# A change to a kernel

A Trainium2 kernel in raw Bass. Each change is traced through the code before it is run; then its result is given, and at the end why.

## The inputs

From the reference program:

~~~python
kernel_name = 'mk_recurrent_d2_jaxref_r4_9887a3'
~~~

The reference program's inputs, by name, type and shape:

~~~text
L0_attn_hidden_states: float32 [8, 1024, 256]
L0_attn_W_xz: float32 [256, 512]
L0_attn_W_dt: float32 [256, 256]
L0_attn_b_dt: float32 [256]
L0_attn_A_log: float32 [256, 16]
L0_attn_W_B: float32 [256, 16]
L0_attn_W_C: float32 [256, 16]
L0_attn_D_skip: float32 [256]
L0_attn_W_out: float32 [256, 256]
L0_attn_v_th: float32 [256]
L0_ffn_kernel: bfloat16 [256, 256]
L0_ffn_input_scale: float32 [1]
L0_ffn_kernel_scale: float32 [1]
L0_ffn_bias: bfloat16 [256]
L1_attn_Wq: float32 [128, 256]
L1_attn_bq: float32 [128]
L1_attn_Wk: float32 [128, 256]
L1_attn_bk: float32 [128]
L1_attn_Wv: float32 [128, 256]
L1_attn_bv: float32 [128]
L1_attn_Wa: float32 [1, 256]
L1_attn_ba: float32 [1]
L1_attn_Wb: float32 [1, 256]
L1_attn_bb: float32 [1]
L1_attn_Wg: float32 [128, 256]
L1_attn_bg: float32 [128]
L1_attn_Wo: float32 [256, 128]
L1_attn_bo: float32 [256]
L1_ffn_q_w: float32 [256, 256]
L1_ffn_q_b: float32 [256]
L1_ffn_k_w: float32 [256, 128]
L1_ffn_k_b: float32 [128]
L1_ffn_v_w: float32 [256, 128]
L1_ffn_v_b: float32 [128]
L1_ffn_o_w: float32 [256, 256]
L1_ffn_o_b: float32 [256]
L1_ffn_router_w: float32 [256, 8]
L1_ffn_router_b: float32 [8]
L1_ffn_w1: float32 [8, 256, 512]
L1_ffn_b1: float32 [8, 512]
L1_ffn_w2: float32 [8, 512, 256]
L1_ffn_b2: float32 [8, 256]
~~~

## The kernel

This version passes the check below. Parts that the changes do not touch are left out, as marked.

~~~python
from contextlib import ExitStack
import numpy as np
import concourse.bass as bass
from concourse import mybir
F32 = mybir.dt.float32
F32R = mybir.dt.float32r
BF16 = mybir.dt.bfloat16
I32 = mybir.dt.int32
U32 = mybir.dt.uint32
ALU = mybir.AluOpType
ACT = mybir.ActivationFunctionType
AX = mybir.AxisListType
B, T, D = 8, 1024, 256
N = B * T
P = 128
H = D // P
S = 16
TILE = 512
SUB = TILE // P
NT = N // TILE
NP = N // P
C = 128
NH, HD = 16, 8
E, FF = 8, 512
EPS = 1e-5
FP8_MAX_TIE = 464.0
LOG_A, LOG_G, BETA, EXP_G, NEG_EXP_G, TO_END_BETA, EXP_END = range(7)
NDEC = 7
SCRATCH = {
    "dec": ([P, NP, 7], "float32"),
    "xn0": ([N, D], "float32"), "x_t": ([H, P, N], "float32"), "z_t": ([H, P, N], "float32"),
    "dt_t": ([H, P, N], "float32"), "u_t": ([H, P, N], "float32"), "xq_t": ([H, P, N], "bfloat16"),
    "bc": ([2 * S, N], "float32"), "y_t": ([H, P, N], "float32"), "xmax": ([P, NP], "float32"),
    "x1": ([N, D], "float32"), "moments1": ([P, 2, NP], "float32"),
    "qd": ([N, C], "float32"), "kd": ([N, C], "float32"), "vd": ([N, C], "float32"),
    "ab": ([P, NP, 2], "float32"), "gate_t": ([C, N], "float32"),
# ... lines 37 to 43 stand in the diff
    def __init__(self, sem, per):
        self.sem, self.per, self.base, self.n = sem, per, 0, 0
    def begin(self, i):
        self.base, self.n = i * self.per, 0
    def end(self):
        assert self.n == self.per, (self.n, self.per)
    def link(self, eng, ins):
        self.mark(ins)
        self.wait(eng)
    def mark(self, ins):
        self.n += 1
        ins.then_inc(self.sem, 1)
    def wait(self, eng):
        eng.wait_ge(self.sem, self.base + self.n)
def pairs(eng, count):
    with eng.Fori(0, count // 2) as turn:
        for par in range(2):
            yield turn * 2 + par, par
def one_ahead(eng, step, count=NT):
    with eng.Fori(0, count // 2 - 1) as turn:
        for par in range(2):
            step(turn * 2 + par, par, True)
    step(count - 2, 0, True)
    step(count - 1, 1, False)
def well_ahead(eng, step, count=NT):
    with eng.Fori(0, count // 2 - 2) as turn:
# ... lines 70 to 73 left out
class Memory:
# ... lines 75 to 77 left out
    def settle(self, eng):
        eng.sem_inc(self.settled, 1)
    def sb(self, name, shape, dt=F32):
        return self.ctx.enter_context(self.nc.sbuf_tensor(f"{self.phase}_{name}", shape, dt))
    def ps(self, name, shape, dt=F32):
        return self.ctx.enter_context(self.nc.psum_tensor(f"{self.phase}_{name}", shape, dt))
    def sem(self, name):
        return self.nc.alloc_semaphore(name=f"{self.phase}_{name}")
# ... lines 86 to 89 left out
def spread(ap, n):
    return ap.rearrange("(a n) -> a n", a=1).to_broadcast([P, n])
# ... lines 92 to 96 left out
def ssm_inputs(nc, A):
    with ExitStack() as ctx:
        m = Memory(nc, ctx, "si")
        two = range(2)
        wxz, wdt, wbc = m.sb("wxz", [P, H, 2 * D]), m.sb("wdt", [P, H, D]), m.sb("wbc", [P, H, 2 * S])
        bdt, sin, rsin = m.sb("bdt", [P, H]), m.sb("sin", [P, 1]), m.sb("rsin", [P, 1])
        ident = m.sb("ident", [P, P])
        x, xn = ([m.sb(f"{n}{k}", [P, SUB, D]) for k in two] for n in ("x", "xn"))
# ... lines 105 to 143 left out
        with nc.Block() as block:
            @block.sync
            def _(sp):
                def load(i, par):
                    sp.dma_start(x[par][:], x_in[i, :, :, :]).then_inc(x_loaded[par], 16)
                def store(i, par, ready, name, buf, sems):
                    sp.wait_ge(ready, i + 1)
                    m.settle(sp)
                    sp.dma_start(tile(name, i), buf[par][:]).then_inc(sems[par], 16)
                def rows_out(i, par, then_load):
                    sp.wait_ge(xn_ready, i + 1)
                    m.settle(sp)
# ... lines 156 to 158 left out
                def step(i, par):
# ... lines 160 to 164 left out
                    m.settle(sp)
# ... lines 166 to 189 left out
            def _(pool):
# ... lines 191 to 193 left out
                def deviation(i):
                    pool.wait_ge(var_ready, i + 1)
                    pool.wait_ge(xn_ready, i)
                    m.settle(pool)
# ... lines 198 to 212 left out
            def _(dve):
                def variance(i, par):
# ... lines 215 to 218 left out
                    m.settle(dve)
# ... lines 220 to 272 left out
                dve.reciprocal(rsin[:], sin[:]).then_inc(rsin_ready, 1)
# ... lines 274 to 310 left out
            def _(pe):
# ... lines 312 to 324 left out
                def step(i, par):
# ... lines 326 to 337 left out
                    for h in range(H):
                        last = project(psZ[:, h, :], [wxz[:, k, D + h * P:D + (h + 1) * P] for k in range(H)], xnT)
# ... lines 340 to 351 left out
def ssm_scan(nc, A):
# ... lines 353 to 358 left out
    with ExitStack() as ctx:
        m = Memory(nc, ctx, "sc")
        two, three = range(2), range(3)
# ... lines 362 to 394 left out
        with nc.Block() as block:
            @block.sync
            def _(sp):
# ... lines 398 to 407 left out
                def c_load(b, n):
                    row = A["bc"].rearrange("r (b a t) -> b r a t", a=1, t=T)[b, S + n, :, :]
                    sp.dma_start(c_row[n % ROWS][:], row.to_broadcast([P, T])).then_inc(c_loaded[n % ROWS], 16)
                def row_load(b, d):
                    row = A["bc"].rearrange("r (b a t) -> b r a t", a=1, t=T)[b, MIXED[d], :, :]
                    sp.dma_start(b_row[d % 2][:], row.to_broadcast([P, T])).then_inc(row_loaded[d % 2], 16)
                def store(b, h):
                    sp.wait_ge(y_ready, b * H + (h + 1))
                    m.settle(sp)
                    sp.dma_start(unit("y_t", b, h), y[h][:]).then_inc(y_st, 16)
                def batch(b, k, place):
                    for n in range(S):
# ... lines 420 to 427 left out
                        if n + ROWS < S or place < 3:
                            sp.wait_ge(prod_ready, done)
                            m.settle(sp)
# ... lines 431 to 466 left out
            def _(act):
                def turned(b, k, h):
# ... lines 469 to 477 left out
                def batch(b, k, place):
                    for n in range(S):
                        for h in two:
# ... lines 481 to 484 left out
                            if own in (TURN + 2, TURN + 3) and place < 3:
                                turned(b + 1, 1 - k, own - (TURN + 2))
# ... lines 487 to 501 left out
                turned(0, 0, 0)
# ... lines 503 to 505 left out
                turned(0, 0, 1)
# ... lines 507 to 609 left out
def ssm_output(nc, A):
    with ExitStack() as ctx:
        m = Memory(nc, ctx, "so")
        wout, kern, kq = m.sb("wout", [P, H, D]), m.sb("kern", [P, H, D], BF16), m.sb("kq", [P, H, D], BF16)
        kv, ke, kr = m.sb("kv", [P, H, D]), m.sb("ke", [P, H, D]), m.sb("kr", [P, H, D])
        vth, vbias = m.sb("vth", [P, H]), m.sb("vbias", [P, H])
        bias = m.sb("bias", [P, D], BF16)
        scales, rscale, both = m.sb("scales", [P, 2]), m.sb("rscale", [P, 2]), m.sb("both", [P, 1])
        xmax, per_tok, bad = m.sb("xmax", [P, NP]), m.sb("per_tok", [P, NP]), m.sb("bad", [P, NP])
        two, SETS = range(2), 4
        y, z, xq = ([m.sb(f"{n}{k}", [P, H, TILE], t) for k in range(SETS)] for n, t in (("y", F32), ("z", F32), ("xq", BF16)))
        x, xn = ([m.sb(f"{n}{k}", [P, SUB, D]) for k in two] for n in ("x", "xn"))
        spike, open_, a = ([m.sb(f"{n}{k}", [P, H, TILE]) for k in two] for n in ("spike", "open", "a"))
        ysp, zsp = m.sb("ysp", [P, H, TILE]), m.sb("zsp", [P, H, TILE])
        g1, grec = ([m.sb(f"{n}{k}", [P, SUB, D], BF16) for k in two] for n in ("g1_", "grec"))
        g0, gs, gden, g = (m.sb(n, [P, SUB, D], BF16) for n in ("g0", "gs", "gden", "g"))
        glog, sg = m.sb("glog", [P, SUB, D]), m.sb("sg", [P, SUB, D])
        s, x1 = ([m.sb(f"{n}{k}", [P, SUB, D]) for k in two] for n in ("s", "x1"))
        psO, psG = ([m.ps(f"{n}{k}", [P, SUB, D]) for k in two] for n in ("psO", "psG"))
# ... lines 629 to 638 left out
        def rows(name, i):
# ... lines 640 to 652 left out
        with nc.Block() as block:
            @block.sync
            def _(sp):
# ... lines 656 to 658 left out
                sp.dma_start(bias[:], spread(A["bias"], D)).then_inc(weights, 16)
# ... lines 660 to 666 left out
                def load_x(i, par):
                    sp.dma_start(x[par][:], rows("x", i)).then_inc(x_loaded[par], 16)
                    sp.dma_start(xn[par][:], rows("xn0", i)).then_inc(x_loaded[par], 16)
                def store(i, par):
                    sp.wait_ge(x1_ready, i + 1)
                    m.settle(sp)
                    sp.dma_start(rows("x1", i), x1[par][:]).then_inc(x1_st[par], 16)
                def step(i, k):
# ... lines 675 to 678 left out
                    if not known(i) or i + SETS < NT:
                        sp.wait_ge(a_ready, i + 1)
                        sp.wait_ge(g_psum, i + 1)
                        m.settle(sp)
# ... lines 683 to 756 left out
            def _(dve):
# ... lines 758 to 760 left out
                own.link(dve, dve.reciprocal(rscale[:], scales[:]))
# ... lines 762 to 839 left out
        self.sem, self.names, self.at = sem, names, 0
# ... lines 841 to 848 left out
def over_chunks(ap, n=SUB):
    return ap.rearrange("p (a d) -> p a d", a=1).to_broadcast([P, n, ap.shape[-1]])
def delta_inputs(nc, A):
    WIDE = 2 * C + 2
    with ExitStack() as ctx:
        m = Memory(nc, ctx, "di")
        two = range(2)
# ... lines 856 to 861 left out
        x, xn = ([m.sb(f"{n}{k}", [P, SUB, D]) for k in two] for n in ("x", "xn"))
# ... lines 863 to 877 left out
        turned, x_head, x_rest = m.sem("turned"), m.sem("x_head"), m.sem("x_rest")
# ... lines 879 to 881 left out
        PART_DMAS, WEIGHTS = 2 * (NH // 4), 14
        def rows(name, i):
# ... lines 884 to 902 left out
        with nc.Block() as block:
            @block.sync
            def _(sp):
                def load(i, par):
                    sp.dma_start(x[par][:], rows("x1", i)).then_inc(loaded[par], 16)
                def step(i, par, b):
                    if has(i, 3):
                        sp.wait_ge(xn_ready, SUB * i + 2 * SUB)
                        m.settle(sp)
                        load(i + 3, 1 - par)
                    sp.wait_ge(f_ready, 3 * i + 1)
                    m.settle(sp)
                    sp.dma_start(A["gate_t"].rearrange("c (i t) -> i c t", t=TILE)[i, :, :], gate[par][:]).then_inc(gate_st[par], 16)
                    sp.wait_ge(tok_ready, SUB * i + SUB)
                    m.settle(sp)
                    sp.dma_start(rows("qd", i), tok[par][:, :, 0, 0:C]).then_inc(tok_st[par], 16)
                    sp.dma_start(rows("vd", i), tok[par][:, :, 1, 0:C]).then_inc(tok_st[par], 16)
                    sp.dma_start(rows("vf", i), tok[par][:, :, 1, C:2 * C]).then_inc(tok_st[par], 16)
# ... lines 921 to 923 left out
                    m.settle(sp)
                    for n, name in enumerate(("qs", "ks")):
                        for j in range(NH // 4):
# ... lines 927 to 929 left out
                    m.settle(sp)
                    sp.dma_start(rows("kd", i), khat[par][:]).then_inc(khat_st[par], 16)
# ... lines 932 to 949 left out
                m.settle(sp)
# ... lines 951 to 955 left out
                for sems, n in ((tok_st, 4), (khat_st, 1), (gate_st, 1), (part_st, PART_DMAS)):
                    for k in two:
                        sp.wait_ge(sems[k], 16 * n * NT // 2)
                        m.settle(sp)
            @block.gpsimd
            def _(pool):
# ... lines 962 to 964 left out
                def deviation(i):
                    pool.wait_ge(var_ready, SUB * i + SUB)
                    later(pool, xn_ready, SUB * i)
                    m.settle(pool)
# ... lines 969 to 971 left out
                def norm(i):
# ... lines 973 to 976 left out
                    m.settle(pool)
# ... lines 978 to 989 left out
            def _(act):
# ... lines 991 to 995 left out
                def head(i, par):
                    act.wait_ge(turned, i + 1)
# ... lines 998 to 1008 left out
                def step(i, par, b):
# ... lines 1010 to 1014 left out
                    act.activation(qk[:, 0, :], psF[1][:], ACT.Identity, bias=fqs[:, 0:1], scale=float(HD) ** -0.5).then_inc(f_ready, 1)
# ... lines 1016 to 1026 left out
            def _(pe):
                pe.wait_ge(ident_made, 2)
                def turn(i, par):
# ... lines 1030 to 1034 left out
                    last.then_inc(turned, 1)
# ... lines 1036 to 1066 left out
            def _(dve):
                dve.memset(wraw[:, :, 1, 2 * C:WIDE], 0.0).then_inc(padded, 1)
                dve.memset(btok[:, 1, 2 * C:WIDE], 0.0).then_inc(padded, 1)
                def variance(i, par):
# ... lines 1071 to 1075 left out
                    m.settle(dve)
                    for s in range(SUB):
                        dve.bn_aggr(mv[:, s, :], stats[:, s, :]).then_inc(var_ready, 1)
                def normalise(i, par):
                    dve.wait_ge(rstd_ready, i + 1)
                    later(dve, turned, i - 1)
# ... lines 1082 to 1117 left out
                dve.tensor_scalar(fqs[:], fqb[:], float(HD) ** -0.5, None, ALU.mult).then_inc(fqs_ready, 1)
# ... lines 1119 to 1125 left out
def delta_invert(nc, A):
    with ExitStack() as ctx:
# ... lines 1128 to 1133 left out
        mag, soft, la, be = (m.sb(n, [P, NP]) for n in ("mag", "soft", "la", "be"))
# ... lines 1135 to 1137 left out
        two = range(2)
# ... lines 1139 to 1168 left out
        def stored(eng, sem, t, per=1):
            if not isinstance(t, int) or t:
                eng.wait_ge(sem, t * (16 * per))
        def rows(name, i):
# ... lines 1173 to 1175 left out
        with nc.Block() as block:
            @block.sync
            def _(sp):
                sp.dma_start(ab[:], A["ab"]).then_inc(ab_in, 16)
                def load(t):
                    for par in two:
                        last_turn(pe_f[par], sp, t, "qgT")
                        m.settle(sp)
                        i = t * 2 + par
                        sp.dma_start(kd[par][:], rows("kd", i)).then_inc(loaded[par], 16)
                        sp.dma_start(qd[par][:], rows("qd", i)).then_inc(loaded[par], 16)
                def front_out(t):
                    for par in two:
                        for at, stage, name, buf in ((dve_f, "kt", "kt", kt), (act_f, "qt", "qt", qt), (pool_f, "dm", "dm", dm),
                                                     (act_f, "qgt", "qgt", qgt)):
                            at[par].wait(sp, t, stage)
                            m.settle(sp)
                            sp.dma_start(mats(name, t * 2 + par), buf[par][:]).then_inc(front_st[par], 16)
                def inverse_out(t):
                    for par in two:
                        dve_d[par].wait(sp, t, "y2")
                        m.settle(sp)
# ... lines 1198 to 1213 left out
            def _(pool):
# ... lines 1215 to 1240 left out
                m.settle(pool)
# ... lines 1242 to 1338 left out
            def _(pe):
# ... lines 1340 to 1348 left out
                def turned(dst, src):
# ... lines 1350 to 1352 left out
                def turned_k(t):
                    for par in two:
# ... lines 1355 to 1357 left out
                        pe_f[par].done(turned(psF[par], kd[par]), "kT")
                def turned_q(t):
                    for par in two:
                        dve_f[par].wait(pe, t, "kt")
                        pe_f[par].done(turned(psF[par], qd[par]), "qT")
# ... lines 1363 to 1372 left out
                def turned_qg(t):
                    for par in two:
                        act_f[par].wait(pe, t, "qg")
                        dve_f[par].wait(pe, t, "nf")
                        pe_f[par].done(turned(psF[par], qg[par]), "qgT")
                def turned_n(t):
                    for par in two:
                        act_f[par].wait(pe, t, "qgt")
                        pe_f[par].done(turned(psF[par], nf[par]), "nT")
                def level(t, l):
                    cur = (l + 1) % 2
                    for par in two:
# ... lines 1385 to 1387 left out
                        pe_d[par].done(turned(ps[par][1], X[par][cur]), f"xt{l}")
# ... lines 1389 to 1445 left out
            def _(dve):
# ... lines 1447 to 1455 left out
                dve.reciprocal(dec[:, :, BETA], be[:]).then_inc(pre_dve, 1)
# ... lines 1457 to 1543 left out
def delta_chunks(nc, A):
# ... lines 1545 to 1547 left out
    with ExitStack() as ctx:
        m = Memory(nc, ctx, "dc")
        W = [P, SUB, P]
        dec, wo, bo = m.sb("dec", [P, NP, NDEC]), m.sb("wo", [P, D]), m.sb("bo", [P, D])
# ... lines 1552 to 1556 left out
        out = [m.sb(f"out{k}", [P, SUB, D]) for k in range(2)]
        psK, psW, psWT, psA, psS, psO = (m.ps(n, W) for n in ("psK", "psW", "psWT", "psA", "psS", "psO"))
        psOut = m.ps("psOut", [P, SUB, D])
# ... lines 1560 to 1566 left out
        def before(at, eng, turn, q, name, steps=1):
# ... lines 1568 to 1578 left out
        def place(name, c, g):
            if name == "gate":
                return A["gate_t"].rearrange("f (b c t) -> c f b t", b=B, t=P)[c, :, g * SUB:(g + 1) * SUB, :]
            if name in ("kd", "vd", "s1"):
                return A[name].rearrange("(b c p) d -> c p b d", b=B, p=P)[c, :, g * SUB:(g + 1) * SUB, :]
            return A[name].rearrange("(b c) p d -> c p b d", b=B)[c, :, g * SUB:(g + 1) * SUB, :]
        with nc.Block() as block:
            @block.sync
            def _(sp):
                sp.dma_start(dec[:], A["dec"]).then_inc(weights, 16)
                sp.dma_start(wo[:], A["w_o"]).then_inc(weights, 16)
                sp.dma_start(bo[:], spread(A["b_o"], D)).then_inc(weights, 16)
                with sp.Fori(0, TURNS) as turn:
                    for q in range(Q):
                        dve_at[q].wait_before(sp, turn)
                        m.settle(sp)
                        pe_at[q].wait_before(sp, turn)
                        m.settle(sp)
                        for n in names:
                            sp.dma_start(buf[n][q][:], place(n, turn * 2 + q // G, q % G)).then_inc(loaded[q], 16)
                for q in range(Q):
                    sp.wait_ge(out_st[q], 16 * TURNS)
                    m.settle(sp)
            @block.gpsimd
            def _(pool):
                for t_ in state + stateT:
                    pool.memset(t_[:], 0.0).then_inc(zeroed, 1)
                with pool.Fori(0, TURNS) as turn:
                    for q in range(Q):
                        dve_at[q].wait(pool, turn, "out")
                        m.settle(pool)
                        pool.dma_start(place("s1", turn * 2 + q // G, q % G), out[q % 2][:]).then_inc(out_st[q], 16)
# ... lines 1611 to 1719 left out
def attention(nc, A):
    QUAD = 4
    ROWS = 3 * HD
    GROUP = P // 2
    MAXROW = GROUP - 2
    NQ = NH // QUAD
# ... lines 1726 to 1742 left out
    with ExitStack() as ctx:
# ... lines 1744 to 1746 left out
        vraw = [m.sb(f"vraw{j}", [P, KC, QUAD * HD]) for j in range(NQ)]
# ... lines 1748 to 1770 left out
        with nc.Block() as block:
            @block.sync
            def _(sp):
                def load(b, j):
                    for name, buf, both, one in (("qs", q4, 0, 2 * HD), ("ks", k4, HD, 0)):
                        src = A[name][b, j, :, :, :].rearrange("k (r h) t -> h (k r) t", h=QUAD)
                        for h in range(QUAD):
                            sp.dma_start(rows_of(buf[j], h, both, 2 * HD).bitcast(F32), src[h, :, :]).then_inc(loaded[j], 16)
                            sp.dma_start(rows_of(buf[j], h, one, HD).bitcast(F32), src[h, 0:HD, :]).then_inc(loaded[j], 16)
                    src = A["vf"].rearrange("(b c p) n -> b p c n", b=B, p=P)[b, :, :, j * QUAD * HD:(j + 1) * QUAD * HD]
                    sp.dma_start(vraw[j][:], src).then_inc(loaded[j], 16)
                def maxima_rows(u, j, b):
                    sp.wait_ge(act_done, u * NE + (turn_entry + 2 - NE) if not isinstance(u, int) or u else 1)
                    m.settle(sp)
# ... lines 1785 to 1787 left out
                def store(u, j, b, half):
                    sp.wait_ge(sums_ready, u * NHALF + (half + 2))
                    m.settle(sp)
                    for h in range(QUAD):
                        dst = A["ao"].rearrange("h q (b s t) -> b h s q t", b=B, t=TILE)[b, j * QUAD + h, half, :, :]
                        sp.dma_start(dst, sums[half][32 * h:32 * h + 2 * HD, :]).then_inc(sums_st[half], 16)
                for j in range(NQ):
                    sp.wait_ge(ready_made, 2 * j + 3)
                    m.settle(sp)
# ... lines 1797 to 1816 left out
                for half in range(NHALF):
                    sp.wait_ge(sums_st[half], UNITS * QUAD * 16 + 16)
                    m.settle(sp)
            @block.gpsimd
            def _(pool):
# ... lines 1822 to 1826 left out
                for j in range(NQ):
                    pool.memset(v4[j][:], 0.0).then_inc(v_ready, 1)
                    pool.wait_ge(v_ready, 2 * j + 1)
                    pool.memset(v4[j][:, :, :, HD:2 * HD], 1.0).then_inc(v_ready, 1)
                    pool.wait_ge(v_ready, 2 * j + 2)
                def spread_values(b, j):
                    pool.wait_ge(loaded[j], b * 16 * LOADS + 16 * LOADS)
                    m.settle(pool)
                    pool.tensor_copy(v4[j][:, :, :, 0:HD], vraw[j][:].rearrange("p c (h r) -> p c h r", r=HD)).then_inc(v_ready, 1)
# ... lines 1836 to 1847 left out
            def _(pe):
# ... lines 1849 to 1883 left out
                def values(u, j, g):
                    half, c = g // KC, g % KC
                    pe.wait_ge(act_done, u * NE + (at_slot[4 * g + 3] + 2))
                    if c == 0:
                        pe.wait_ge(sums_ready, u * NHALF + (half + 1))
                    if g == 0:
                        pe.wait_ge(v_ready, u + (2 * NQ + 1))
                    for n, h in enumerate(KEYED):
                        last = pe.matmul(psV[32 * h:32 * h + 32, :], v4[j][:, c, h, :], probs[:, slot(j, at_slot[4 * g + n]), :],
                                         start=(c == 0), stop=(c == KC - 1))
                    last.then_inc(summed, 1)
# ... lines 1895 to 1922 left out
                def sequence(b, final):
                    for j in range(NQ):
                        u = b * NQ + j
                        last_unit = final and j == NQ - 1
                        for s, at, over in steps():
# ... lines 1928 to 1934 left out
                            if s % 2:
                                values(u, j, s // 2 - 1)
# ... lines 1937 to 1939 left out
            def _(act):
# ... lines 1941 to 1943 left out
                def turned(u, e):
# ... lines 1945 to 1957 left out
                def sequence(b, final):
                    for j in range(NQ):
                        u = b * NQ + j
                        for e in range(OPEN, NE):
                            if e == MIDDLE:
                                collect(u, 0)
                            if e == turn_entry:
                                turned(u, e)
# ... lines 1966 to 1994 left out
                    top_at.done(dve.tensor_copy(split2[:, 0, :, :].bitcast(F32R), top[j % 2][:]), "head")
                    top_at.wait(dve, u, "head")
                    top_at.done(dve.tensor_tensor(split2[:, 1, :, :], top[j % 2][:], split2[:, 0, :, :], ALU.subtract), "rest")
                def unit(u, j):
                    for t in range(MT):
                        maximum(u, j, t)
                    minus_max(u, j)
                dve.wait_ge(ready_made, 2 * NQ + 2)
                for u in range(UNITS):
                    unit(u, u % NQ)
FT = FF // P
TILES = 2 * N // TILE + E - 1
CB, NB = T // P, T // TILE
def products(pe, out, parts, start, stop):
    for n, (a, b) in enumerate(parts):
        last = pe.matmul(out, a, b, start=start and n == 0, stop=stop and n == len(parts) - 1)
    return last
def route(nc, A, K):
    with ExitStack() as ctx:
        m = Memory(nc, ctx, "er")
        two = range(2)
        wo, rw, rb = m.sb("wo", [P, D]), m.sb("rw", [P, H, E]), m.sb("rb", [P, E])
        ob, b1 = m.sb("ob", [P, H]), m.sb("b1", [P, E, FT])
        ident, before, ones = m.sb("ident", [P, P]), m.sb("before", [P, P]), m.sb("ones", [P, P])
        number, tilenum = m.sb("number", [P, E]), m.sb("tilenum", [P, TILES])
        resets = m.sb("resets", [P, E, CB])
# ... lines 2021 to 2027 stand in the diff
        top = m.sb("top", [P, NP, E])
        index, indexf = m.sb("index", R, U32), m.sb("indexf", R)
        mx, total, norm = m.sb("mx", [P, CB]), m.sb("total", [P, CB]), m.sb("norm", [P, NP])
        chunk, upto = m.sb("chunk", [P, E, CB]), m.sb("upto", [P, E, CB])
        spot = m.sb("spot", [P, 2, CB])
        first, taken = m.sb("first", [P, E]), m.sb("taken", [P, E])
        count, tiles_of, until = m.sb("count", [P, E], I32), m.sb("tiles_of", [P, E]), m.sb("until", [P, E])
        allone = m.sb("allone", [P, E])
        passed, behind = m.sb("passed", [P, TILES, E]), m.sb("behind", [P, TILES, E])
        which, start = m.sb("which", [P, TILES]), m.sb("start", [P, TILES])
        psT, psW = [m.ps(f"psT{k}", [P, SUB, P]) for k in two], [m.ps(f"psW{k}", [P, FF]) for k in two]
        psL, psB, psA = [m.ps(f"psL{k}", [P, TILE]) for k in two], m.ps("psB", [P, TILE]), m.ps("psA", [P, 4, P])
        weights, late, consts = m.sem("weights"), m.sem("late"), m.sem("consts")
# ... lines 2041 to 2051 stand in the diff
        sums = psB[:, 0:E * FT].rearrange("p (e f) -> p e f", f=FT)
        logits = [psL[k][:, 0:CB * E].rearrange("p (c e) -> p c e", e=E) for k in two]
        rank = [psA[:, 3, k * CB * E:(k + 1) * CB * E] for k in two]
        def flat(ap):
            return ap.rearrange("p a b -> p (a b)")
        def per_chunk(ap):
            return ap.rearrange("p (c a) -> p c a", a=1).to_broadcast(R)
        def per_expert(ap, n=CB):
            return ap.rearrange("p (a e) -> p a e", a=1).to_broadcast([P, n, E])
# ... lines 2061 to 2083 stand in the diff
            def _(pool):
                identity(nc, pool, ident, consts)
                pool.memset(ones[:], 1.0).then_inc(consts, 1)
                pool.wait_ge(consts, 3)
                pool.affine_select(out=before[:], in_=ones[:], compare_op=ALU.is_gt, fill=0.0, base=0,
                                   pattern=[[1, P]], channel_multiplier=-1).then_inc(consts, 1)
                pool.iota(number[:], pattern=[[1, E]], base=0, channel_multiplier=0,
                          allow_small_or_imprecise_dtypes=True).then_inc(consts, 1)
                pool.iota(tilenum[:], pattern=[[1, TILES]], base=0, channel_multiplier=0,
                          allow_small_or_imprecise_dtypes=True).then_inc(consts, 1)
                pool.memset(resets[:], 1.0).then_inc(consts, 1)
                pool.memset(allone[:], 1.0).then_inc(consts, 1)
                pool.wait_ge(consts, 8)
                pool.memset(resets[:, :, 0:1], 0.0).then_inc(consts, 1)
                pool.iota(first[:], pattern=[[N, E]], base=0, channel_multiplier=0,
                          allow_small_or_imprecise_dtypes=True).then_inc(consts, 1)
                pool.memset(rows[:, :, P:P + 4], 0.0).then_inc(named, 1)
                pool.wait_ge(named, 1)
                pool.iota(rows[:, :, P:P + 1].rearrange("p c a -> p (c a)"), pattern=[[P, NP]], base=1, channel_multiplier=1,
                          allow_small_or_imprecise_dtypes=True).then_inc(named, 1)
                pool.wait_ge(named, 2)
                for b in range(B):
                    pool.wait_ge(spots_ready, b + 1)
                    pool.wait_ge(rows_ready, (b + 1) * NB)
                    m.settle(pool)
                    for c in range(b * CB, (b + 1) * CB):
                        for k in two:
                            pool.indirect_dma_start(
                                out=A["xs"], out_offset=bass.IndirectOffsetOnAxis(ap=K.spot[:, k, c:c + 1], axis=0),
                                in_=rows[:, c, :], in_offset=None).then_inc(scattered, 16)
                pool.wait_ge(scattered, 2 * NP * 16)
            @block.scalar
            def _(act):
                def tile(i):
                    act.wait_ge(turned, i + 1)
                    act.activation(rows[:, i * SUB:(i + 1) * SUB, 0:P], psT[i % 2][:], ACT.Copy).then_inc(rows_ready, 1)
                def fold(e):
                    act.wait_ge(folded, e + 1)
                    act.activation(K.w1[0][:, e, :], psW[e % 2][:], ACT.Copy).then_inc(head1, 1)
                    act.wait_ge(raw_loaded[e % 2], 32 * (e // 2 + 1))
                    act.activation(flat(K.w2[0][:, e, :, :]), flat(raw2[e % 2][:]), ACT.Copy).then_inc(head2, 1)
# ... lines 2125 to 2140 left out
            def _(pe):
# ... lines 2142 to 2153 left out
                def tile(i):
                    b, t = i // NB, i % NB
                    pe.wait_ge(aon_ready, i + 1)
                    if i >= 2:
                        pe.wait_ge(rows_ready, i - 1)
                    if t == 0 and b >= 2:
                        pe.wait_ge(lg_made, b - 1)
                    for s in range(SUB):
                        pe.transpose(psT[i % 2][:, s, :], aon[i % 2][:, s * P:(s + 1) * P], ident[:])
                    for s in range(SUB):
                        last = pe.matmul(logits[b % 2][:, t * SUB + s, :], aon[i % 2][:, s * P:(s + 1) * P], wr[:], start=True, stop=True)
                    last.then_inc(turned, 1)
                def fold(e):
                    pe.wait_ge(raw_loaded[e % 2], 32 * (e // 2 + 1))
                    if e >= 2:
                        pe.wait_ge(rest1, e - 1)
                    for h in range(H):
                        last = pe.matmul(psW[e % 2][:], foT[:, h, :], raw1[e % 2][:, h, :], start=(h == 0), stop=(h == H - 1))
                    for f in range(FT):
                        for h in range(H):
                            last = pe.matmul(sums[:, e, f:f + 1], raw1[e % 2][:, h, f * P:(f + 1) * P], ob[:, h:h + 1],
                                             start=(h == 0), stop=(h == H - 1))
                    last.then_inc(folded, 1)
                def ranks(b):
                    pe.wait_ge(mask_ready, b + 1)
                    pe.matmul(rank[0], before[:], flat(mask[:]), start=True, stop=True)
                    pe.matmul(rank[1], ones[:], flat(mask[:]), start=True, stop=True).then_inc(ranked, 1)
                pe.wait_ge(act_wr, 1)
                pe.wait_ge(bias_made, 1)
                for b in range(B):
                    tile(b * NB)
                    tile(b * NB + 1)
                    fold(b)
                    if b:
                        ranks(b - 1)
                ranks(B - 1)
            @block.vector
            def _(dve):
# ... lines 2192 to 2197 stand in the diff
                for h in range(H):
                    dve.tensor_scalar(obw[:, h, :], ones[:], ob[:, h:h + 1], None, ALU.mult).then_inc(obw_made, 1)
                dve.wait_ge(act_wr, 1)
                dve.tensor_tensor(bias[:], psA[:, 2, E:2 * E], rb[:], ALU.add).then_inc(bias_made, 1)
# ... lines 2202 to 2213 stand in the diff
                    dve.wait_ge(head2, e + 1)
                    dve.tensor_tensor(flat(K.w2[1][:, e, :, :]), flat(raw2[e % 2][:]),
                                      flat(K.w2[0][:, e, :, :]).bitcast(F32), ALU.subtract).then_inc(rest2, 1)
                def choose(b):
                    cs = slice(b * CB, (b + 1) * CB)
                    dve.wait_ge(turned, (b + 1) * NB)
                    dve.wait_ge(bias_made, 1)
                    dve.tensor_tensor(lg[:], logits[b % 2], per_expert(bias[:]), ALU.add).then_inc(lg_made, 1)
                    dve.wait_ge(lg_made, b + 1)
                    then(dve.tensor_reduce(mx[:], lg[:], AX.X, ALU.max))
                    dve.tensor_tensor(lg[:], lg[:], per_chunk(mx[:]), ALU.subtract).then_inc(sub_ready, 1)
                    dve.wait_ge(ex_ready, b + 1)
                    then(dve.tensor_reduce(total[:], ex[:], AX.X, ALU.add))
                    then(dve.reciprocal(total[:], total[:]))
                    then(dve.tensor_tensor(lg[:], ex[:], per_chunk(total[:]), ALU.mult))
                    for c in range(CB):
                        step.mark(dve.max(top[:, b * CB + c, :], lg[:, c, :]))
                    step.wait(dve)
                    for c in range(CB):
                        step.mark(dve.max_index(index[:, c, :], top[:, b * CB + c, :], lg[:, c, :]))
                    step.wait(dve)
                    then(dve.tensor_copy(indexf[:], index[:]))
                    chosen = lambda k: indexf[:, :, k:k + 1].to_broadcast(R)
                    step.mark(dve.tensor_tensor(pick0[:], per_expert(number[:]), chosen(0), ALU.is_equal))
                    then(dve.tensor_tensor(pick1[:], per_expert(number[:]), chosen(1), ALU.is_equal))
                    dve.tensor_tensor(mask[:], pick0[:], pick1[:], ALU.add).then_inc(mask_ready, 1)
                    step.mark(dve.tensor_copy(rows[:, cs, P + 1:P + 2], indexf[:, :, 0:1]))
# ... lines 2241 to 2266 left out
                dve.wait_ge(folded, E)
                dve.tensor_tensor(K.b1[:], psB[:, 0:E * FT], flat(b1[:]), ALU.add).then_inc(biased, 1)
                then(dve.tensor_scalar(taken[:], number[:], float(N), None, ALU.mult))
# ... lines 2270 to 2275 left out
                then(dve.tensor_tensor(passed[:], tilenum[:].rearrange("p (i a) -> p i a", a=1).to_broadcast([P, TILES, E]),
# ... lines 2277 to 2281 left out
                then(dve.scalar_tensor_tensor(out=start[:], in0=which[:], scalar=float(N // TILE), in1=start[:],
# ... lines 2283 to 2288 left out
                then(dve.reciprocal(norm[:], norm[:]))
# ... lines 2290 to 2292 left out
def compute(nc, A, K):
    with ExitStack() as ctx:
        m = Memory(nc, ctx, "ex")
        two = range(2)
        x, y = [m.sb(f"x{k}", [P, SUB, P + 4]) for k in two], [m.sb(f"y{k}", [P, SUB, D]) for k in two]
# ... lines 2298 to 2305 left out
        psY = [m.ps(f"psY{k}", [P, 2, D]) for k in two]
        made = m.sem("made")
        x_loaded, y_st = [m.sem(f"x_loaded{k}") for k in two], [m.sem(f"y_st{k}") for k in two]
        turned, x_head, x_rest = m.sem("turned"), m.sem("x_head"), m.sem("x_rest")
# ... lines 2310 to 2327 left out
        with nc.Block() as block:
            @block.sync
            def _(sp):
                def load(i, par):
                    later(sp, turned, i - 1)
                    later(sp, named, i - 1)
                    m.settle(sp)
# ... lines 2335 to 2344 left out
            def _(pool):
                def store(i, par):
                    pool.wait_ge(slot_ready, i + 1)
                    for half in two:
                        pool.wait_ge(y_ready, 2 * i + half + 1)
                        m.settle(pool)
# ... lines 2351 to 2355 left out
                for k in two:
                    pool.iota(spare[k][:], pattern=[[P, SUB]], base=1 + 2 * N + k * TILE, channel_multiplier=1,
# ... lines 2358 to 2362 left out
            def _(act):
                def expert(i):
                    return act.value_load(K.tile_expert[0:1, bass.ds(i, 1)], min_val=0, max_val=E - 1)
                def turn_head(i, par):
                    act.wait_ge(turned, i + 1)
# ... lines 2368 to 2387 left out
            def _(pe):
                pe.wait_ge(made, 2)
                def turn(i, par):
# ... lines 2391 to 2394 left out
                    last.then_inc(turned, 1)
# ... lines 2396 to 2427 left out
            def _(dve):
# ... lines 2429 to 2441 left out
                def place(i, par):
# ... lines 2443 to 2448 left out
                    dve.tensor_scalar(pad[:, 1, :], first, K.tile_name[:, bass.ds(i, 1)], float(N),
# ... lines 2450 to 2462 left out
                def collect(i, par):
                    e = expert(i)
                    for half in two:
                        dve.wait_ge(out_psum, 2 * i + half + 1)
                        bias = K.b2[:, bass.ds(e, 1), :].to_broadcast([P, 2, D])
# ... lines 2468 to 2481 left out
def combine(nc, A, K):
    BUFS = 3
    with ExitStack() as ctx:
        m = Memory(nc, ctx, "ec")
        two, bufs = range(2), range(BUFS)
        y = [m.sb(f"y{k}", [P, 2, SUB, D]) for k in bufs]
        x1, s1 = ([m.sb(f"{n}{k}", [P, SUB, D]) for k in bufs] for n in ("x1", "s1"))
        known, shift = m.sb("known", [P, 2, NP]), m.sb("shift", [P, NP])
        xn, gin, th, res = ([m.sb(f"{n}{k}", [P, SUB, D]) for k in two] for n in ("xn", "gin", "th", "res"))
        part = m.sb("part", [P, SUB, D])
# ... lines 2492 to 2496 left out
        def rows(ap, i):
            return ap.rearrange("(i s p) d -> i p s d", p=P, s=SUB)[i, :, :, :]
        with nc.Block() as block:
            @block.sync
            def _(sp):
                def load(i):
                    k = i % BUFS
                    sp.dma_start(x1[k][:], rows(A["x1"], i)).then_inc(x_loaded[k], 16)
                    for j in two:
                        of_j = A["ys"][1 + j * N:1 + (j + 1) * N, :]
                        sp.dma_start(y[k][:, j, :, :], rows(of_j, i)).then_inc(y_loaded[k], 16)
                    sp.dma_start(s1[k][:], rows(A["s1"], i)).then_inc(s_loaded[k], 16)
# ... lines 2509 to 2511 left out
                for i in range(NT):
                    sp.wait_ge(res_ready, i + 1)
                    m.settle(sp)
                    sp.dma_start(rows(A["out"], i), res[i % 2][:]).then_inc(out_st[i % 2], 16)
# ... lines 2516 to 2540 left out
            def _(dve):
# ... lines 2542 to 2558 left out
                def gated(i):
# ... lines 2560 to 2567 left out
                    dve.scalar_tensor_tensor(out=res[i % 2][:], in0=res[i % 2][:], scalar=0.5, in1=s1[k][:],
# ... lines 2569 to 2580 left out
class Cleared:
    def __init__(self, m, A):
        self.rows, self.zeros, self.made, self.stored = A["xs"], m.sb("zeros", [P, SUB, A["xs"].shape[1]]), m.sem("zeros_made"), m.sem("cleared")
        self.count = A["xs"].shape[0] // TILE
        self.per = self.count // ((B - 1) * (NH // 4))
        assert self.per * (B - 1) * (NH // 4) == self.count
    def make(self, eng):
        eng.memset(self.zeros[:], 0.0).then_inc(self.made, 1)
    def store(self, sp, u):
        for k in range(self.per):
            dst = self.rows.rearrange("(i s p) d -> i p s d", s=SUB, p=P)[u * self.per + k, :, :, :]
# ... lines 2592 to 2594 left out
class Kept:
    def __init__(self, nc, ctx, outer):
        self.share = Memory(nc, outer, "el").sb("share", [P, 2, NP])
        m = Memory(nc, ctx, "ek")
        two = range(2)
        self.w1 = [m.sb(f"w1{part}", [P, E, FF], F32R) for part in two]
        self.w2 = [m.sb(f"w2{part}", [P, E, FT, D], F32R) for part in two]
        self.b1, self.b2 = m.sb("b1", [P, E * FT]), m.sb("b2", [P, E, D])
# ... lines 2603 to 2613 left out
def build(nc, A, phases=None):
# ... lines 2615 to 2618 left out
def _layout(inputs):
# ... lines 2620 to 2623 left out
    keys = np.arange(P).reshape(NH // 4, 4, HD).transpose(0, 2, 1).reshape(-1)
    used = np.arange(2 * P).reshape(NH, 2 * HD)[:, :HD].reshape(-1)[keys]
    laid = dict(
        x=ssm("hidden_states").reshape(N, D), w_xz=ssm("W_xz"), w_dt=ssm("W_dt"), b_dt=ssm("b_dt"),
# ... lines 2628 to 2637 left out
def kernel(**inputs):
# ... lines 2639 to 2641 left out
    arrays, A = {}, {}
    for name, value in _layout(inputs).items():
        arrays[f"in_{name}"] = value
        A[name] = nc.dram_tensor(f"in_{name}", value.shape, mybir.dt.from_np(value.dtype), kind="ExternalInput").ap()
    kinds = {"float32": F32, "bfloat16": BF16}
    for name, (shape, dtype) in SCRATCH.items():
        A[name] = nc.dram_tensor(f"scratch_{name}", shape, kinds[dtype]).ap()
    A["out"] = nc.dram_tensor("out_dram", (N, D), F32, kind="ExternalOutput").ap()
    build(nc, A)
    r = run_bass_kernel_spmd(nc, [arrays], core_ids=[0])
    return r.results[0]["out_dram"].reshape(B, T, D)
~~~

## The check

Each version is built for the chip and then run in the instruction-level simulator with its race detector on. The run must end, and the outputs must be finite and agree with the reference within bounds. A version can fail by a data race, a semaphore race, a deadlock, NaN or inf, wrong values, a read of memory that it has not written, or a refusal by the build. The simulator fills memory that was never written with NaN and refuses most reads of bytes that still belong to an earlier tile. The race detector takes semaphore waits and drains, with what follows from them, as order. Queue order serves between TensorE's matmuls and transposes, except in the row-tile case below; on another engine it does not order a compute instruction's write after an earlier compute instruction's read, whatever the distance. It also counts as data races, when nothing orders them, two engines on one PSUM bank and 32-partition quadrant, reads included; two matmuls from different row tiles of one tiling mode into one bank and quadrant; and two Pool instructions in which different Q7 cores both read or both write the same 16 partitions, the cores being counted from each operand's start partition. A wait on an engine's compute instruction covers its earlier compute instructions. Most reads of SBUF or PSUM bytes last written under another tensor's name are refused, padding included.

## Change 1, to the kernel above

~~~diff
--- before.py
+++ after.py
@@ -37,7 +37,7 @@
     "qs": ([B, NH // 4, 2, 32, T], "float32"), "ks": ([B, NH // 4, 2, 32, T], "float32"), "vf": ([N, P], "float32"),
     "inv": ([NP, P, P], "float32"), "dm": ([NP, P, P], "float32"), "kt": ([NP, P, P], "float32"),
     "qt": ([NP, P, P], "float32"), "qgt": ([NP, P, P], "float32"),
-    "s1": ([N, D], "float32"), "ao": ([NH, 2 * HD, N], "float32"),
+    "s1": ([N, D], "float32"), "ao": ([NH, 2 * HD, N], "float32"), "inv_sum": ([NH, N], "float32"),
     "xs": ([(NT * E + 12) * TILE, P + 4], "float32"), "ys": ([1 + 3 * N + 2 * TILE, D], "float32"),
 }
 class Chain:
@@ -2021,7 +2021,10 @@
         foT, obw, wr, bias = m.sb("foT", [P, H, P]), m.sb("obw", [P, H, P]), m.sb("wr", [P, E]), m.sb("bias", [P, E])
         raw1, raw2 = [m.sb(f"raw1{k}", [P, H, FF]) for k in two], [m.sb(f"raw2{k}", [P, FT, D]) for k in two]
         ao = [m.sb(f"ao{k}", [P, 2, TILE]) for k in two]
-        rs, aon = [m.sb(f"rs{k}", [P, TILE]) for k in two], [m.sb(f"aon{k}", [P, TILE]) for k in two]
+        aon = [m.sb(f"aon{k}", [P, TILE]) for k in two]
+        PARTS, AHEAD = 4, NT // 4
+        SPAN = NH * N // P // PARTS
+        sums_in, inverse = m.sb("sums_in", [P, PARTS, SPAN]), m.sb("inverse", [P, PARTS, SPAN])
         rows = m.sb("rows", [P, NP, P + 4])
         R = [P, CB, E]
         lg, ex, pick0, pick1, mask, place = (m.sb(n, R) for n in ("lg", "ex", "pick0", "pick1", "mask", "place"))
@@ -2041,11 +2044,16 @@
         ao_loaded, raw_loaded = [m.sem(f"ao_loaded{k}") for k in two], [m.sem(f"raw_loaded{k}") for k in two]
         pe_fo, act_fo, pe_wr, act_wr = m.sem("pe_fo"), m.sem("act_fo"), m.sem("pe_wr"), m.sem("act_wr")
         obw_made, bias_made, lg_made = m.sem("obw_made"), m.sem("bias_made"), m.sem("lg_made")
-        rs_ready, aon_ready, turned, rows_ready = m.sem("rs"), m.sem("aon"), m.sem("turned"), m.sem("rows")
+        aon_ready, turned, rows_ready = m.sem("aon"), m.sem("turned"), m.sem("rows")
         folded, head1, head2, rest1, rest2 = (m.sem(n) for n in ("folded", "head1", "head2", "rest1", "rest2"))
         biased, ex_ready, own, ranked = m.sem("biased"), m.sem("ex_ready"), m.sem("own"), m.sem("ranked")
         sub_ready, mask_ready, spots_ready = m.sem("sub"), m.sem("mask_ready"), m.sem("spots")
         scattered, named = m.sem("scattered"), m.sem("named")
+        sums_loaded, inverse_ready = m.sem("sums_loaded"), m.sem("inverse")
+        inverse_st = [m.sem(f"inverse_st{g}") for g in range(PARTS)]
+        sums_of = A["ao"][:, HD, :].rearrange("h (g p c) -> g h p c", g=PARTS, c=SPAN)
+        inverse_of = A["inv_sum"].rearrange("h (g p c) -> g h p c", g=PARTS, c=SPAN)
+        inverse_rows = A["inv_sum"].rearrange("h (i a t) -> i h a t", a=1, t=TILE)
         ao_in = A["ao"].rearrange("h (k r) (i t) -> i k h r t", k=2, t=TILE)
         w1_in = A["w1"].rearrange("e (h p) f -> e p h f", p=P)
         w2_in = A["w2"].rearrange("e (f p) d -> e p f d", p=P)
@@ -2061,23 +2069,40 @@
         with nc.Block() as block:
             @block.sync
             def _(sp):
+                def values(i):
+                    sp.dma_start(ao[i % 2][:, 0, :], ao_in[i, 0, :, :, :]).then_inc(ao_loaded[i % 2], 16)
+                def inverses(i):
+                    sp.wait_ge(inverse_st[i // AHEAD], 16)
+                    sp.dma_start(ao[i % 2][:, 1, :], inverse_rows[i, :, :, :].to_broadcast([NH, HD, TILE])).then_inc(ao_loaded[i % 2], 16)
+                def weights_of(e):
+                    if e >= 2:
+                        sp.wait_ge(folded, e - 1)
+                        sp.wait_ge(rest2, e - 1)
+                        m.settle(sp)
+                    sp.dma_start(raw1[e % 2][:], w1_in[e, :, :, :]).then_inc(raw_loaded[e % 2], 16)
+                    sp.dma_start(raw2[e % 2][:], w2_in[e, :, :, :]).then_inc(raw_loaded[e % 2], 16)
+                for g in range(PARTS):
+                    sp.dma_start(sums_in[:, g, :], sums_of[g, :, :, :]).then_inc(sums_loaded, 16)
                 for dst, src in ((wo[:], A["fo"][0:P, :]), (rw[:], halves(A["rw"])), (rb[:], spread(A["rb"], E)),
                                  (ob[:], column(A["fob"])), (b1[:], A["b1"].rearrange("e (f p) -> p e f", p=P))):
                     sp.dma_start(dst, src).then_inc(weights, 16)
-                for i in range(NT):
-                    if i >= 2:
-                        sp.wait_ge(aon_ready, i - 1)
-                        m.settle(sp)
-                    for k in two:
-                        sp.dma_start(ao[i % 2][:, k, :], ao_in[i, k, :, :, :]).then_inc(ao_loaded[i % 2], 16)
+                values(0)
+                values(1)
+                for g in range(PARTS):
+                    sp.wait_ge(inverse_ready, g + 1)
+                    m.settle(sp)
+                    sp.dma_start(inverse_of[g, :, :, :], inverse[:, g, :]).then_inc(inverse_st[g], 16)
+                    if g == 0:
+                        weights_of(0)
+                inverses(0)
+                inverses(1)
+                for i in range(2, NT):
+                    sp.wait_ge(aon_ready, i - 1)
+                    m.settle(sp)
+                    values(i)
+                    inverses(i)
                     if i % 2 == 0:
-                        e = i // 2
-                        if e >= 2:
-                            sp.wait_ge(folded, e - 1)
-                            sp.wait_ge(rest2, e - 1)
-                            m.settle(sp)
-                        sp.dma_start(raw1[e % 2][:], w1_in[e, :, :, :]).then_inc(raw_loaded[e % 2], 16)
-                        sp.dma_start(raw2[e % 2][:], w2_in[e, :, :, :]).then_inc(raw_loaded[e % 2], 16)
+                        weights_of(i // 2)
                 sp.dma_start(flat(K.b2[:]), spread(A["b2"].rearrange("e d -> (e d)"), E * D)).then_inc(late, 16)
                 sp.wait_ge(late, 16)
             @block.gpsimd
@@ -2192,6 +2217,9 @@
                 step = Chain(own, 0)
                 def then(ins):
                     step.link(dve, ins)
+                dve.wait_ge(sums_loaded, 16 * PARTS)
+                for g in range(PARTS):
+                    dve.reciprocal(inverse[:, g, :], sums_in[:, g, :]).then_inc(inverse_ready, 1)
                 dve.wait_ge(weights, 80)
                 dve.wait_ge(consts, 10)
                 dve.wait_ge(named, 2)
@@ -2202,12 +2230,8 @@
                 def tile(i):
                     dve.wait_ge(ao_loaded[i % 2], 32 * (i // 2 + 1))
                     if i >= 2:
-                        dve.wait_ge(aon_ready, i - 1)
-                    dve.reciprocal(rs[i % 2][:], ao[i % 2][:, 1, :]).then_inc(rs_ready, 1)
-                    dve.wait_ge(rs_ready, i + 1)
-                    if i >= 2:
                         dve.wait_ge(turned, i - 1)
-                    dve.tensor_tensor(aon[i % 2][:], ao[i % 2][:, 0, :], rs[i % 2][:], ALU.mult).then_inc(aon_ready, 1)
+                    dve.tensor_tensor(aon[i % 2][:], ao[i % 2][:, 0, :], ao[i % 2][:, 1, :], ALU.mult).then_inc(aon_ready, 1)
                 def fold(e):
                     dve.wait_ge(head1, e + 1)
                     dve.tensor_tensor(K.w1[1][:, e, :], psW[e % 2][:], K.w1[0][:, e, :].bitcast(F32), ALU.subtract).then_inc(rest1, 1)
~~~

### Trace

1. The hunks, in order.
- Hunk 1 adds the DRAM scratch `inv_sum`, `[NH, N]` = [16, 8192], float32.
- Hunk 2 removes `rs`. It adds `PARTS` = 4, `AHEAD` = 16 // 4 = 4, `SPAN` = 16·8192 // 128 // 4 = 256, and the SBUF tensors `sums_in` and `inverse`, each [128, 4, 256].
- Hunk 3 removes `rs_ready`. It adds `sums_loaded`, `inverse_ready`, `inverse_st[0..3]` and the views `sums_of`, `inverse_of`, `inverse_rows`.
- Hunk 4 rewrites the SP stream of `route`: loads of `sums_in`, stores of `inverse`, loads of `ao` through `values` and `inverses`, loads of `raw1` and `raw2` through `weights_of`. It touches `ao_loaded`, `raw_loaded`, `folded`, `rest2`, `aon_ready`.
- Hunk 5 adds four VectorE reciprocals behind a wait on `sums_loaded`.
- Hunk 6 drops the reciprocal in VectorE's `tile`, with the waits on `aon_ready` and `rs_ready`; the product reads `ao[i % 2][:, 1, :]`.

2. Shapes and indices. `sums_of` splits 8192 tokens as g·p·c with g = 4 and c = 256, so p = 8. One part is [16, 8, 256], 32768 elements, the same count as `sums_in[:, g, :]` = [128, 256]. Partition 8h + p holds the tokens g·2048 + p·256 onward of head h. `inverse_of` uses the same pattern, so each reciprocal returns to its own head and token. Tile i covers tokens 512i to 512i + 511, which lie in part i // 4: i = 0 gives 0, i = 7 gives 1, i = 15 gives 3. That equals `i // AHEAD`. The broadcast [16, 8, 512] fills partition 8h + r, the layout that `ao_in` gives slot 0. The Trainium skill, page "DMA: Bandwidth & Descriptors", allows a DMA source to repeat elements, and the destination names each element once.

3. Is row `HD` of `ao` written, and is it the sum? The attention `store` writes 16 partitions per head, all `2 * HD` rows. The line `pool.memset(v4[j][:, :, :, HD:2 * HD], 1.0)` makes rows 8 to 15 the same sum, so row 8 alone serves all eight. The boundary between phases is left out; the new load is the same kind of read in the same SP stream as `ao_in`.

4. Space. `rs` gave up 2 × 2048 bytes per partition; `sums_in` and `inverse` take 2 × 4096. Growth is 4096 bytes and five semaphores net; neither total can be formed from the printed lines.

5. The reciprocal chain. Four DMAs raise `sums_loaded` to 64, and VectorE waits for `16 * PARTS` = 64, the full count. The operands are float32 SBUF to SBUF, legal on VectorE. The four write disjoint columns of `inverse` and raise `inverse_ready` to 1, 2, 3, 4. SP waits for g + 1 before storing part g. Each store has its own `inverse_st[g]`, and `inverses(i)` waits for 16 on it before reading `inv_sum`. The DRAM read is therefore ordered after the write. The `weights` loads are unchanged, five DMAs against `dve.wait_ge(weights, 80)`.

6. `ao_loaded`. Each tile still adds 32 to its buffer's semaphore: `values(0)` and `inverses(0)` give 32 on buffer 0, as `32 * (i // 2 + 1)` expects; i = 15 expects 256, eight tiles of 32. The loads of tile i ≥ 2 stand behind `sp.wait_ge(aon_ready, i - 1)`, so the product of tile i − 2 has read both slots, and later increments cannot fill an earlier wait.

7. The removed VectorE waits. The wait on `aon_ready` guarded the overwrite of `rs`, which is gone. The write of `aon[i % 2]` keeps `dve.wait_ge(turned, i - 1)`; TensorE's tile i − 2 raised `turned` after its last read of that buffer and had itself waited on `aon_ready`, which orders the earlier write too. Nothing is lost here.

8. The calls of `weights_of`. The old loop ran `for i in range(NT)` and loaded e = i // 2 at every even i: 0, 1, …, 7. The new stream calls `weights_of(0)` at g = 0, then `weights_of(i // 2)` for even i in `range(2, NT)`. Does the shifted start skip expert 1? i = 2 gives e = 1, i = 4 gives e = 2, i = 8 gives e = 4, i = 14 gives e = 7. All eight are loaded once, and e ≥ 1 at the same i as before. `raw_loaded[0]` reaches 32, 64, 96, 128 for e = 0, 2, 4, 6, matching `32 * (e // 2 + 1)`; buffer 1 likewise for e = 1, 3, 5, 7. The guards on `folded` and `rest2` are carried over unchanged.

9. Is there a cycle at the start? SP issues the `sums_in` loads with no wait. VectorE needs only those for its reciprocals. SP then waits on `inverse_ready`, issues the stores, `weights_of(0)`, and `inverses(0)`, `inverses(1)`, which wait only on the store of part 0. VectorE's tiles 0 and 1 then run and raise `aon_ready` to 2. At i = 2 SP needs `aon_ready` ≥ 1. From there its blocking waits are the old ones plus `inverse_st[g]`, whose stores were all issued before the loop. No new edge points back.

10. The neighbours on SP. Every printed SP wait on a compute engine's semaphore before a DMA is followed by `m.settle(sp)`, and the new wait on `inverse_ready` has one. The wait on `inverse_st` in `inverses` has none. Is the DMA then unordered? That wait is on a DMA completion count and directly precedes the load in the same stream. The Trainium skill, on the same DMA page, states that waits happen on the issuing sequencer before dispatch, and gives this form for a DMA that reads what an earlier one wrote. In the loop the order is wait on `aon_ready`, settle, `values(i)`, wait on `inverse_st`, load; the `aon_ready` wait precedes both loads. The construction of `settled` is left out.

11. The neighbours on VectorE. After the reciprocals come waits and the writes of `obw`, which share no bytes with `inverse` or `sums_in`. The new product takes both inputs from `ao[i % 2]`, both starting at partition 0, so the quadrant condition for two SBUF inputs holds. Slot 1 is written under the name `ao` by `inverses(i)` before the read. The values are the same reciprocals of the same sums, carried through float32 unchanged.

12. Weighing. Indices, counts and orders all close, and no fault was followed to a failure. The riskiest new access is the read of `inv_sum` in `inverses`, closed by `sp.wait_ge(inverse_st[i // AHEAD], 16)`. The remaining exposure is the 4096 bytes of added SBUF and the three-dimensional DRAM patterns against 128-partition tiles at build. The forecast is that this version passes.

Verdict before the run: it passes the check (chance of passing: 80 in 100).

### Result

The version passed the check.

## Why change 1 passed

A near version failed with a semaphore race:

~~~text
SemaphoreRace: SP (I-31803) waits for semaphore $136 er_inverse_st >= 16, which can be met by SP (I-31790) (incremented it to 16) and also by SP (I-31801) (incremented it to 64): on hardware the wait may pass after either.
~~~

From that version to this one:

~~~diff
--- before.py
+++ after.py
@@ -2050,5 +2050,6 @@
         sub_ready, mask_ready, spots_ready = m.sem("sub"), m.sem("mask_ready"), m.sem("spots")
         scattered, named = m.sem("scattered"), m.sem("named")
-        sums_loaded, inverse_ready, inverse_st = m.sem("sums_loaded"), m.sem("inverse"), m.sem("inverse_st")
+        sums_loaded, inverse_ready = m.sem("sums_loaded"), m.sem("inverse")
+        inverse_st = [m.sem(f"inverse_st{g}") for g in range(PARTS)]
         sums_of = A["ao"][:, HD, :].rearrange("h (g p c) -> g h p c", g=PARTS, c=SPAN)
         inverse_of = A["inv_sum"].rearrange("h (g p c) -> g h p c", g=PARTS, c=SPAN)
@@ -2072,5 +2073,5 @@
                     sp.dma_start(ao[i % 2][:, 0, :], ao_in[i, 0, :, :, :]).then_inc(ao_loaded[i % 2], 16)
                 def inverses(i):
-                    sp.wait_ge(inverse_st, 16 * (i // AHEAD + 1))
+                    sp.wait_ge(inverse_st[i // AHEAD], 16)
                     sp.dma_start(ao[i % 2][:, 1, :], inverse_rows[i, :, :, :].to_broadcast([NH, HD, TILE])).then_inc(ao_loaded[i % 2], 16)
                 def weights_of(e):
@@ -2091,5 +2092,5 @@
                     sp.wait_ge(inverse_ready, g + 1)
                     m.settle(sp)
-                    sp.dma_start(inverse_of[g, :, :, :], inverse[:, g, :]).then_inc(inverse_st, 16)
+                    sp.dma_start(inverse_of[g, :, :, :], inverse[:, g, :]).then_inc(inverse_st[g], 16)
                     if g == 0:
                         weights_of(0)
~~~

The version most easily breaks at the DRAM round trip through `inv_sum`: four stores are issued in `for g in range(PARTS)` with no wait on completion between them, and `inverses(i)` then loads what one of them wrote. It holds because each store has its own semaphore, `.then_inc(inverse_st[g], 16)`, and the load stands behind `sp.wait_ge(inverse_st[i // AHEAD], 16)`. Only the store of part `i // AHEAD` can raise that semaphore to 16.

The near version put all four stores on one `inverse_st` and waited for `16 * (i // AHEAD + 1)`. For i = 0 that is 16, while four stores can be in flight, 64 in all. The message names this wait, I-31803, and two increments that can meet it: I-31790 (to 16) and I-31801 (to 64), likely the stores of parts 0 and 3.

The rule comes from the Trainium skill, page "DMA: Bandwidth & Descriptors": DMA completion is not in issue order, and with several DMAs on one semaphore a later one's increments can fill an earlier count. Message and page agree. The shared `sums_loaded` is safe because its wait, `16 * PARTS` = 64, is the full count. A chip run of either version: not run.

The trace in hindsight. Step 5 decided it: it noted one `inverse_st[g]` per store, the wait for 16 before the read of `inv_sum`, and the full count of 64 on `sums_loaded`. Step 12 named that read as the riskiest access.

Step 3 rested on the left-out boundary between phases, step 4 on SBUF and semaphore totals that could not be formed, step 10 on the left-out construction of `settled`. The result settles these for the build and the simulator: the 4096 added bytes fit, the DRAM patterns against 128-partition tiles build, and the wait on `inverse_st` needs no `m.settle(sp)` for the detector.

To carry over. When a change splits a DMA store into parts that are in flight together and a later DMA waits for one part, check that the wait is on a semaphore only that part increments, or for the full count of all parts, or that every increment it does not count is ordered after the wait or after the increments it counts.
